# A change to a kernel

A Trainium2 kernel in raw Bass. Each change is traced through the code before it is run; then its result is given, and at the end why.

## The inputs

From the reference program:

~~~python
kernel_name = 'mk_metaformer_d4_conv_nchw512_r4_8f98a1'
~~~

The reference program's inputs, by name, type and shape:

~~~text
x: float32 [2, 128, 48, 48]
L0_conv_gn_w: float32 [128]
L0_conv_gn_b: float32 [128]
L0_conv_qkv_w: float32 [384, 128, 3, 3]
L0_conv_qkv_b: float32 [384]
L0_conv_scale: float32 [8]
L0_conv_out_w: float32 [128, 128, 3, 3]
L0_conv_out_b: float32 [128]
L0_ffn_gate_w: float32 [128, 8]
L0_ffn_w1: float32 [8, 128, 512]
L0_ffn_b1: float32 [8, 512]
L0_ffn_w2: float32 [8, 512, 128]
L0_ffn_b2: float32 [8, 128]
L0_ffn_ln_g: float32 [128]
L0_ffn_ln_b: float32 [128]
L1_conv_Wq: float32 [16, 128]
L1_conv_bq: float32 [16]
L1_conv_Wk: float32 [16, 128]
L1_conv_bk: float32 [16]
L1_conv_Wv: float32 [128, 128]
L1_conv_bv: float32 [128]
L1_ffn_Wr: float32 [128, 8]
L1_ffn_br: float32 [8]
L1_ffn_W1: float32 [8, 128, 512]
L1_ffn_b1: float32 [8, 512]
L1_ffn_W2: float32 [8, 512, 128]
L1_ffn_b2: float32 [8, 128]
L2_conv_conv_w: float32 [32, 128, 1, 1]
L2_conv_conv_b: float32 [32]
L2_conv_conv_k_w: float32 [1, 2, 1, 1]
L2_conv_conv_k_b: float32 [1]
L2_conv_conv_k2_w: float32 [1, 2, 1, 1]
L2_conv_conv_k2_b: float32 [1]
L2_conv_conv_kernel_w: float32 [25, 1, 1, 1]
L2_conv_conv_kernel_b: float32 [25]
L2_conv_conv_kernel2_w: float32 [9, 1, 1, 1]
L2_conv_conv_kernel2_b: float32 [9]
L2_conv_adap_bias: float32 [32]
L2_conv_atrous_bias: float32 [32]
L2_conv_fuse_w: float32 [128, 64, 1, 1]
L2_conv_fuse_b: float32 [128]
L2_ffn_weight: float32 [128, 128]
L2_ffn_bias: float32 [128]
L3_conv_dw_w: float32 [128, 1, 3, 3]
L3_conv_dw_b: float32 [128]
L3_conv_bn1_g: float32 [128]
L3_conv_bn1_b: float32 [128]
L3_conv_bn1_m: float32 [128]
L3_conv_bn1_v: float32 [128]
L3_conv_pw_w: float32 [128, 128, 1, 1]
L3_conv_pw_b: float32 [128]
L3_conv_bn2_g: float32 [128]
L3_conv_bn2_b: float32 [128]
L3_conv_bn2_m: float32 [128]
L3_conv_bn2_v: float32 [128]
L3_ffn_router_w: float32 [128, 8]
L3_ffn_w1: float32 [8, 128, 256]
L3_ffn_w2: float32 [8, 256, 128]
L3_ffn_w3: float32 [8, 128, 256]
~~~

## The kernel

This version passes the check below. Parts that the changes do not touch are left out, as marked.

~~~python
import math
import concourse.bass as bass
from concourse import mybir
from concourse.alu_op_type import AluOpType as ALU
from contextlib import ExitStack
F32 = mybir.dt.float32
F32R = mybir.dt.float32r
BF16 = mybir.dt.bfloat16
I32 = mybir.dt.int32
ACT = mybir.ActivationFunctionType
AX = mybir.AxisListType
ds = bass.ds
B, C, H, W = 2, 128, 48, 48
ROWS = B * H
TR = 8
T = TR * W
NT = ROWS // TR
TB = H // TR
NTOK = ROWS * W
NC = NTOK // 128
CH = T // 128
# ... lines 22 to 24 left out
E = 8
QY, QX = 3, 8
WY, WX = QY + 6, QX + 6
# ... lines 28 to 36 left out
PARTS = {1: 2, 2: 3}
JUDGED = C + E
TILES = {top: (top * (NTOK // PARTS[top]) + E * 127) // 128 for top in (1, 2)}
SLOTS = {top: -(-TILES[top] // GROUP) * GROUP for top in (1, 2)}
# ... lines 41 to 58 left out
PARAMS = Params([
    ("identity", 128), ("ones", 128), ("group_mean", 128),
    ("earlier", 128), ("tile_number", SLOTS[2]), ("order", E), ("lower", E * E),
# ... lines 62 to 73 left out
class Stage:
    def __init__(self, nc, name):
        self.nc, self.name, self.sems, self.ctx = nc, name, [], ExitStack()
    def sb(self, name, shape, dt=F32):
        return self.ctx.enter_context(self.nc.sbuf_tensor(f"{self.name}_{name}", shape, dt))
    def ps(self, name, shape=(128, 512), dt=F32):
        return self.ctx.enter_context(self.nc.psum_tensor(f"{self.name}_{name}", list(shape), dt))
    def sem(self, name):
        s = self.nc.alloc_semaphore(f"{self.name}_{name}")
        self.sems.append(s)
        return s
    def __enter__(self):
        return self
    def __exit__(self, *error):
        if error[0] is None:
            self.nc.clear_and_free_semaphores(self.sems)
            self.nc.all_engine_barrier()
            self.ctx.close()
def rows48(ap):
    return ap.rearrange("p (r w) -> p r w", w=W)
def chunk(tensor, n):
    return tensor[:, :, :].rearrange("p r w -> p (r w)")[:, n * 128:(n + 1) * 128]
def along(ap, n):
# ... lines 97 to 103 stand in the diff
        stats = s.sb("stats", [128, NC, 6])
        total, apart, squared, var, shifted, inv_var = (s.sb(n, [128, NC]) for n in ("total", "apart", "squared", "var", "shifted", "inv_var"))
        scale, shift = s.sb("scale", [128, NC]), s.sb("shift", [128, NC])
        normed = [s.sb(f"normed{u}", [128, CH, C]) for u in range(HELD)]
        turned = [s.ps(f"turned{u}") for u in range(2)]
        back = [s.ps(f"back{u}") for u in range(HELD)]
        rows_turned, copied, measured, step, root_in, root_out, scale_ready = map(
            s.sem, ("rows_turned", "copied", "measured", "step", "root_in", "root_out", "scale_ready"))
        normed_by_dve, normed_by_act, turned_back, stored = map(s.sem, ("normed_by_dve", "normed_by_act", "turned_back", "stored"))
        by_dve, by_act = range(CH - 1), range(CH - 1, CH)
# ... lines 114 to 124 stand in the diff
                        last = pe.transpose(turned[t % 2][:, j * 128:(j + 1) * 128], chunk(X, t * CH + j), P("identity"))
                    last.then_inc(rows_turned, 1)
                for t in range(NT):
                    pe.wait_ge(normed_by_dve, t + 1)
                    pe.wait_ge(normed_by_act, t + 1)
                    if t >= HELD:
                        pe.wait_ge(stored, t - HELD + 1)
                    for j in range(CH):
                        last = pe.transpose(back[t % HELD][:, j * 128:(j + 1) * 128], normed[t % HELD][:, j, :], P("identity"))
                    last.then_inc(turned_back, 1)
            @block.scalar
            def _(act):
# ... lines 137 to 144 left out
                for t in range(NT + LAG):
                    if t < NT:
# ... lines 147 to 152 left out
                    k = t - LAG
                    if k >= 0:
                        act.wait_ge(turned_back, k + 1)
                        act.activation(out_tile(k), rows48(back[k % HELD][:, 0:T]), ACT.Copy).then_inc(stored, 1)
# ... lines 157 to 162 stand in the diff
                        last = dve.bn_stats(stats[:, n, :], rows[:, n, :])
                last.then_inc(measured, 1)
                dve.wait_ge(measured, 1)
                link(dve.tensor_tensor(total[:, :], stats[:, :, 1], stats[:, :, 4], ALU.add))
# ... lines 167 to 170 left out
                link(dve.tensor_scalar(shifted[:, :], squared[:, :], 1 / C, eps, ALU.mult, ALU.add))
# ... lines 172 to 189 left out
def group_norm(nc, P, XN, high, low, full, weights, weights_high, weights_low, weights_loaded, tables, tables_rounded, tables_loaded, clears, cleared):
    with Stage(nc, "gn") as s:
# ... lines 192 to 198 left out
        step, moments_ready, grouped_ready, inv_ready, rstd_ready, affine_ready, weights_split, second_ready = map(
            s.sem, ("step", "moments_ready", "grouped_ready", "inv_ready", "rstd_ready", "affine_ready", "weights_split", "second_ready"))
        side_rounded = s.sem("side_rounded")
        def inside(image, b):
            return image[:, b * PW + 1:b * PW + 1 + H, 1:1 + W]
        with nc.Block() as block:
            @block.sync
            def _(sp):
                for target, source in clears:
                    sp.dma_start(target, source).then_inc(cleared, 16)
            @block.gpsimd
            def _(pool):
                clear_padding(pool, high)
                clear_padding(pool, low)
                pool.wait_ge(tables_loaded, 32)
                for rounded in tables_rounded:
                    last = pool.memset(rounded[:, :, :].bitcast(F32), 0.0)
                last.then_inc(side_rounded, 1)
                pool.wait_ge(side_rounded, 1)
                for rounded, given in zip(tables_rounded, tables):
                    last = pool.tensor_copy(rounded[0:1 + QY + QX, :, :], given[:, :, :])
                last.then_inc(side_rounded, 1)
                pool.wait_ge(side_rounded, 2)
                pool.tensor_scalar(tables_rounded[1][0:1, :, :], P("scale", rows=1).rearrange("p (h a) -> p h a", a=1)
                                   .broadcast_to([1, NH, NQ]), -1.0, None, ALU.mult)
                pool.wait_ge(weights_split, 1)
                pool.tensor_tensor(weights_low, weights, weights_high, ALU.subtract)
            @block.vector
            def _(dve):
# ... lines 228 to 252 left out
                dve.tensor_tensor(inside(low, 1), full[:, H:2 * H, :], inside(high, 1), ALU.subtract)
            @block.tensor
            def _(pe):
                pe.wait_ge(moments_ready, 1)
                pe.matmul(grouped[:, 0:2 * B], P("group_mean"), moments[:, :, :].rearrange("p b s -> p (b s)"),
                          start=True, stop=True).then_inc(grouped_ready, 1)
            @block.scalar
            def _(act):
                act.wait_ge(weights_loaded, 32)
                act.activation(weights_high, weights, ACT.Copy).then_inc(weights_split, 1)
                act.wait_ge(inv_ready, 1)
                act.activation(rstd[:, :], inv[:, :], ACT.Sqrt).then_inc(rstd_ready, 1)
# ... lines 265 to 271 stand in the diff
    HELD = 3
    QS = 3
    with Stage(nc, "l0") as s:
        strip = [s.sb(f"strip{k}", [128, QY, W]) for k in range(2)]
        with ExitStack() as early:
            def of_early(n, shape, dt=F32):
                return early.enter_context(nc.sbuf_tensor(f"l0_{n}", shape, dt, side="right"))
# ... lines 279 to 282 left out
            parts = [of_early(f"parts{k}", [128, 2, QY * W], F32R) for k in range(2)]
# ... lines 284 to 294 left out
        scores = [s.ps(f"scores{u}") for u in range(2)]
# ... lines 296 to 298 left out
        conv_ready, conv_used, skipped, step = map(s.sem, ("conv_ready", "conv_used", "skipped", "step"))
        squared, summed, inv_ready, factor_ready, scaled = (
            [s.sem(f"{n}{m}") for m in range(2)] for n in ("squared", "summed", "inv_ready", "factor_ready", "scaled"))
        prepared, weights_rounded, weights_split = map(s.sem, ("prepared", "weights_rounded", "weights_split"))
        zeroed = [s.sem(f"zeroed{k}") for k in range(QS)]
        queries_loaded = [s.sem(f"queries_loaded{k}") for k in range(QS)]
        parts_rounded, parts_split, keys_rounded, keys_split, values_staged = map(
            s.sem, ("parts_rounded", "parts_split", "keys_rounded", "keys_split", "values_staged"))
        scored, exped, v_turned, v_ready, mixed_ready, sums_inverted, own_ready, normed_ready, o_turned, o_stored, strip_rounded, strip_split = map(
            s.sem, ("scored", "exped", "v_turned", "v_ready", "mixed_ready", "sums_inverted", "own_ready", "normed_ready",
                    "o_turned", "o_stored", "strip_rounded", "strip_split"))
        out_ready, out_used, out_step = map(s.sem, ("out_ready", "out_used", "out_step"))
        images = (Q, K, V)
        END = 12 * 6.2 + 2.0
        def x_ready(engine, n):
            engine.wait_ge(out_used, n + 1)
        OC, STEPS = 6.2, 3
# ... lines 316 to 318 left out
        def send_paced(engine, move):
            if move == 0:
                engine.wait_ge(out_step, STEPS * 7)
        following, loads = follow(Lead(judge_at, 2, (OC * 7 - 0.2, OC * 11 - 0.2), 2, END, 0, OC * 7 + 1.0, 1.3), x_ready, send_paced)
# ... lines 323 to 333 left out
        def windows(image, n):
            at = n % UPS * 2
            first, second = (min(max(bx * QX - 3, 0), W - WX) for bx in (at, at + 1))
# ... lines 337 to 348 left out
        with nc.Block() as block:
            @block.sync
            def _(sp):
                for k in range(STRIPS):
                    if k < QS:
                        sp.wait_ge(zeroed[k], 1)
                    else:
                        sp.wait_ge(scored, (k - QS + 1) * UPS)
                    sp.wait_ge(parts_split, k + 1)
                    for h in range(NH):
                        part = slice(h * DH, (h + 1) * DH)
                        sp.dma_start(queries[k % QS][part, h, :, :].bitcast(F32), parts[k % 2][part, :, :].bitcast(F32)).then_inc(queries_loaded[k % QS], 16)
                sp.wait_ge(o_turned, UNITS)
                for target, source, arrived in loads:
                    sp.dma_start(target, source).then_inc(arrived, 16)
                following.engines.sync.run(END)
            @block.gpsimd
            def _(pool):
# ... lines 367 to 389 left out
                for m in range(2):
                    pool.wait_ge(scaled[m], NT)
# ... lines 392 to 395 left out
                for n in range(HELD, UNITS):
                    stage(n)
                    k = n // UPS
                    if n % UPS == 0 and k <= 9:
                        pool.wait_ge(weights_rounded, 1)
                        pool.tensor_tensor(wout_low[:, k - 1, :], wout[:, k - 1, :], wout_high[:, k - 1, :], ALU.subtract).then_inc(weights_split, 1)
# ... lines 402 to 409 left out
            def _(pe):
# ... lines 411 to 418 left out
                def sum_heads(m, t):
# ... lines 420 to 422 left out
                    pe.matmul(lengths[m][:, 0:T], P("same_head"), squares[m][:, :, :].rearrange("p r w -> p (r w)"), start=True, stop=True).then_inc(summed[m], 1)
# ... lines 424 to 439 left out
                def turn_values(n):
# ... lines 441 to 444 left out
                    elif n == 1:
                        pe.wait_ge(inv_ready[1], NT)
# ... lines 447 to 449 left out
                def weigh(n):
# ... lines 451 to 455 left out
                    else:
                        pe.wait_ge(conv_used, NT * 3)
# ... lines 458 to 462 left out
                def turn(n):
# ... lines 464 to 467 left out
                    for g in range(2):
                        target = turned_o[u][:, 0:2 * HG * NQ].rearrange("c (r g x) -> c r g x", g=2, x=QX)[:, :, g, :]
                        last = pe.transpose(target, normed[u][:, g, :], P("identity", rows=HG * NQ, width=HG * NQ))
                    last.then_inc(o_turned, 1)
                def convolve_out(t):
                    b, i = t // TB, t % TB
                    pe.wait_ge(strip_split, b * SPI + min(i * TR + TR, H - 1) // QY + 1)
                    if t >= 2:
                        pe.wait_ge(out_used, t - 1)
                    for k, (tap, w, x) in enumerate(out_of):
                        row = b * PW + i * TR + tap // 3
                        last = pe.matmul(rows48(scores[t % 2][:, 0:T]), w[:, tap, :], x[:, row:row + TR, tap % 3:tap % 3 + W],
                                         start=k == 0, stop=k == len(out_of) - 1)
                        if k % (len(out_of) // STEPS) == 0:
# ... lines 482 to 487 stand in the diff
                        convolve(t, c, 0, HALF)
                        if c > 0:
                            sum_heads(c - 1, t)
# ... lines 491 to 507 left out
            def _(act):
                act.preload_act_table(ACT.Sqrt)
                def evacuate(t, c):
                    act.wait_ge(conv_ready, t * 3 + c + 1)
                    act.activation(images[c][:, rows_of(t), :], rows48(conv[c][:, 0:T]), ACT.Identity, bias=P("qkv_b", first=c, width=1)).then_inc(conv_used, 1)
# ... lines 513 to 515 left out
                def round_queries(k):
# ... lines 517 to 519 left out
                    act.activation(parts[k % 2][:, 0, :], strip_of(Q, k), ACT.Copy).then_inc(parts_rounded, 1)
                def round_strip(k):
                    act.wait_ge(o_stored, (k + 1) * UPS)
                    act.activation(padded_rows(high, k), strip[k % 2][:, :, :], ACT.Copy).then_inc(strip_rounded, 1)
# ... lines 524 to 535 left out
                for n in range(UNITS):
# ... lines 537 to 540 left out
                    act.activation(probs[u][:, :, :, :].rearrange("k g p q -> k (g p q)"), scores[u][0:KEYS, 0:2 * NH * NQ], ACT.Exp).then_inc(exped, 1)
# ... lines 542 to 544 left out
                    if n == 0:
                        act.activation(wout_high, wout[:, :, :], ACT.Copy).then_inc(weights_rounded, 1)
# ... lines 547 to 554 left out
            def _(dve):
                link = Chain(dve, step)
                def square(m, t):
                    dve.wait_ge(conv_used, t * 3 + m + 1)
                    dve.tensor_tensor(squares[m][:, :, :], images[m][:, rows_of(t), :], images[m][:, rows_of(t), :], ALU.mult).then_inc(squared[m], 1)
                def invert(m, t):
                    dve.wait_ge(summed[m], t + 1)
                    link(dve.tensor_scalar(factor[m][:, :, :], rows48(lengths[m][:, 0:T]), 1e-6, None, ALU.add))
                    dve.reciprocal(factor[m][:, :, :], factor[m][:, :, :]).then_inc(inv_ready[m], 1)
                def scale(m, t):
                    dve.wait_ge(factor_ready[m], t + 1)
                    dve.tensor_tensor(images[m][:, rows_of(t), :], images[m][:, rows_of(t), :], squares[m][:, :, :], ALU.mult).then_inc(scaled[m], 1)
                def round_keys(n):
# ... lines 568 to 570 left out
                    dve.tensor_copy(held(keys[n % HELD][:, 0, :, :]), windows(K, n)).then_inc(keys_rounded, 1)
# ... lines 572 to 585 left out
                def gather(n):
                    u, k = n % 2, n // UPS
                    dve.wait_ge(o_turned, n + 1)
                    if n % UPS == 0 and k >= 2:
                        dve.wait_ge(strip_split, k - 1)
# ... lines 591 to 597 stand in the diff
                    scale(0, t)
                    if t == NT - 3:
                        dve.memset(queries[0][:, :, :, :].bitcast(F32), 0.0).then_inc(zeroed[0], 1)
                    if t == NT - 2:
# ... lines 602 to 612 left out
                def additions():
                    for t in range(NT):
                        yield OC * t + OC - 0.2
                        dve.wait_ge(out_ready, t + 1)
                        dve.scalar_tensor_tensor(X[:, rows_of(t), :], rows48(scores[t % 2][:, 0:T]), P("out_b"), X[:, rows_of(t), :], ALU.add, ALU.add).then_inc(out_used, 1)
                following.engines.vector.alongside(additions(), END)
class Programs:
    def __init__(self, *programs):
        self.due = []
        for number, program in enumerate(programs):
            self.advance(number, program)
    def advance(self, number, program):
        time = next(program, None)
        if time is not None:
            self.due.append((time, number, program))
    def run(self, until=math.inf):
        while self.due:
            entry = min(self.due, key=lambda entry: entry[0:2])
            if entry[0] >= until:
                return
            self.due.remove(entry)
            self.advance(*entry[1:])
    def alongside(self, program, until):
        for time in program:
            self.run(min(time, until))
        self.run(until)
# ... lines 639 to 642 left out
class Lead:
    def __init__(self, judge_at, parts, rank_at, banks, end, sends_from, send_at, send_gap):
        self.judge_at, self.parts, self.rank_at, self.banks, self.end = judge_at, parts, rank_at, banks, end
        self.sends_from, self.send_at, self.send_gap = sends_from, send_at, send_gap
class Mixture:
    def __init__(self, allocate, banks, engines, finish, rows_copied, slots_ready):
# ... lines 649 to 655 stand in the diff
    TP = NP // CH
    tiles = TILES[top]
    groups = SLOTS[top] // G
    HID = 256 if gated_unit else 512
    HC = HID // 128
    OWN = w_in.shape[1] // E
    SENT = 1.3 * NP * top
    COST = 1.45 if gated_unit else 1.95
    led = lead.parts if lead else 0
    turned_banks = lead.banks if lead else 2
    from_end = lead.end + 1.0 if lead else 0.0
# ... lines 667 to 675 left out
    PACED = 2 * (parts - 1) * MOVES
    first_move = lead.sends_from if lead else 0
    def begun(move):
        half = PACED // 2
# ... lines 680 to 683 left out
    def fetched_at(b, i):
        if b == parts - 1:
            return expert_at[b] + tiles * COST + 6.0 + i * SENT / TP
        return max(expert_at[b + 1] + 6.0, expert_at[0] + begun((parts - 1 + b) * MOVES + i * MOVES // TP) * COST) + 2.0
    s = Stage(nc, name)
    both = range(parts)
# ... lines 690 to 693 left out
    logits, below_peak, left, near, place, pick, peak, best, behind, summed, weight, counted = ({} for _ in range(12))
    tiles_of, starts, ends, lower, slot, slot_at, past, passed, code, codes = ({} for _ in range(10))
    x_in, xg, own, gated, h, y, turned, x_turned, pre, out = ([] for _ in range(10))
    def allocate(b, sb):
# ... lines 698 to 711 left out
        lower[b] = sb(f"{name}_lower{b}", [128, E, E])
        past[b] = sb(f"{name}_past{b}", [1, groups * G, E])
# ... lines 714 to 718 left out
    rows_turned, rows_copied, x_turned_ready, xg_ready, own_ready, pre_ready, gate_ready, h_ready, out_ready, y_ready, back_turned, added = map(
        s.sem, ("rows_turned", "rows_copied", "x_turned_ready", "xg_ready", "own_ready", "pre_ready", "gate_ready", "h_ready",
                "out_ready", "y_ready", "back_turned", "added"))
    measured, root_in, root_out, scale_ready, tokens_ready, kept_ready, picked, ranked, slots_ready, codes_ready, exp_in, exp_out, landed, mixing, step = (
# ... lines 723 to 728 stand in the diff
    def per_token(ap):
        return along(ap, E)
    def every(ap, n):
# ... lines 732 to 734 left out
    def placed(b):
        return (out[1] if apart_placed(b) else turned[0])[:, 0:(NP + 1) * E]
# ... lines 737 to 740 left out
    def expert_of(engine, b):
        held = {}
        def load(m):
            g = m // G
            if g not in held:
                held.clear()
                held[g] = engine.value_load(codes[b][0:1, ds(g, 1)], min_val=0, max_val=E ** (2 * G) - 1)
        def expert(m):
            first = next(iter(held))
            return (held[first] >> (3 * (m - first * G))) & (E - 1)
        return load, expert
    def tensor_program(pe):
        def part(b):
# ... lines 754 to 766 left out
            pe.wait_ge(rows_copied, (b + 1) * TP)
# ... lines 768 to 775 left out
            load, expert = expert_of(pe, b)
            for r in range(-2, tiles + 2):
                yield expert_at[b] + r * COST
                n = b * tiles + r
                if 0 <= r + 2 < tiles:
# ... lines 781 to 785 left out
                    pe.transpose(x_turned[n % 2][:, 0:128], x_in[g % XIN][:, a, :], P("identity")).then_inc(x_turned_ready, 1)
# ... lines 787 to 809 left out
            for i in range(TP):
                yield fetched_at(b, i + 1) + (4 if b == parts - 1 else 8)
                n = b * TP + i
                if i == 0:
                    pe.wait_ge(slots_ready[parts - 1], top)
                if n >= 2:
                    pe.wait_ge(added, n - 1)
# ... lines 817 to 892 left out
    def vector_program(dve):
        def part(b):
# ... lines 895 to 984 left out
            load, expert = expert_of(dve, b)
            for r in range(-2, tiles + 2):
# ... lines 987 to 1005 left out
                elif 0 <= r - 2 < tiles:
                    u, a = b * groups + (r - 2) // G, (r - 2) % G
                    dve.wait_ge(out_ready, n - 2 + 1)
                    if u >= 2:
                        dve.wait_ge(stored[u % 2], u // 2 * 16)
                    dve.tensor_tensor(y[u % 2][:, a, :], out[n % 2][:, 0:C], b2[:, ds(expert(r - 2) * C, C)], ALU.add).then_inc(y_ready, 1)
            for i in range(TP + 1):
# ... lines 1013 to 1028 left out
                if i >= 1:
                    n = b * TP + i - 1
                    dve.wait_ge(back_turned, n + 1)
                    dve.tensor_tensor(tile(X, n), tile(X, n), rows48(turned[n % 2][:, 0:T]), ALU.add).then_inc(added, 1)
        return Programs(*[part(b) for b in both])
    def gpsimd_program(pool):
# ... lines 1035 to 1041 left out
        def fetch(b, n, k):
            if n == 0 and k == 0:
                last = (b + 1) * groups
                pool.wait_ge(landed[b], 16 * NP * top)
                for u in range(2):
                    pool.wait_ge(stored[u], (last + 1 - u) // 2 * 16)
            pool.indirect_dma_start((tokens[b] if k == 0 else others[b])[:, n, :], None, results[b],
                                    bass.IndirectOffsetOnAxis(ap=slot_at[b][k][:, n:n + 1], axis=0)).then_inc(fetched[b][n // CH], 16)
        def moves():
            yield sent_at
            pool.wait_ge(*slots_cleared)
# ... lines 1053 to 1072 left out
    def sync_program(sp):
        def fetch(b):
            for i in range(groups):
                yield expert_at[b] + max((i - 2) * G, i * 0.1 - 2) * COST
                g = b * groups + i
                if i == 0:
                    sp.wait_ge(landed[b], 16 * NP * top)
                if g >= XIN:
                    sp.wait_ge(x_turned_ready, until(g - XIN))
                sp.dma_start(x_in[g % XIN][:, :, :], of_group(slots[b], i)).then_inc(x_loaded[g % XIN], 16)
        def store(b):
            for i in range(groups):
                yield expert_at[b] + (i + 1) * G * COST + 5
# ... lines 1086 to 1097 stand in the diff
        with s:
            for b in range(led, parts):
                allocate(b, lambda n, shape, dt=F32: s.ctx.enter_context(nc.sbuf_tensor(n, shape, dt)))
            x_in[:] = [s.sb(f"x_in{u}", [128, G, C]) for u in range(XIN)]
            xg[:] = [s.sb(f"xg{u}", [128, 128]) for u in range(RING)]
            own[:] = [s.sb(f"own{u}", [128, OWN]) for u in range(RING)]
            if gated_unit:
# ... lines 1105 to 1107 left out
            turned[:], out[:], x_turned[:], pre[:] = ([s.ps(f"{n}{u}") for u in range(2)] for n in ("turned", "out", "x_turned", "pre"))
            with nc.Block() as block:
                @block.tensor
                def _(pe):
                    engines.tensor.run()
                @block.scalar
                def _(act):
                    engines.scalar.run()
                @block.vector
                def _(dve):
                    engines.vector.run()
                @block.gpsimd
                def _(pool):
                    engines.gpsimd.run()
# ... lines 1122 to 1127 stand in the diff
    KC = KEYS // 128
    GROUPS = KEYS // T
    GS = B * GROUPS
    PIECES = 5
# ... lines 1132 to 1135 left out
    SCORES = 2
    RING = 6
    with Stage(nc, "at") as s:
        q, k = (s.sb(n, [STK, NTOK], F32R) for n in ("q", "k"))
        v = s.sb("v", [128, NC, VC])
        with ExitStack() as first:
            high = [first.enter_context(nc.sbuf_tensor(f"at_high{m}", [128, T], F32R)) for m in range(2)]
        probs = [s.sb(f"probs{r}", [128, T]) for r in range(RING)]
        projected, copied, proj_used, valued, values_used = map(s.sem, ("projected", "copied", "proj_used", "valued", "values_used"))
# ... lines 1145 to 1152 left out
        scores = [s.ps(f"scores{u}") for u in range(SCORES)]
# ... lines 1154 to 1156 left out
        q_staged, sampled_ready, sampled_used, peaks_ready, peaks_turned, peaks_staged, scored, exped, mixed_ready, normed_ready, mix_turned, added, step = map(
            s.sem, ("q_staged", "sampled_ready", "sampled_used", "peaks_ready", "peaks_turned", "peaks_staged", "scored", "exped",
                    "mixed_ready", "normed_ready", "mix_turned", "added", "step"))
        peak_step, inv_ready = s.sem("peak_step"), s.sem("inv_ready")
        PERIOD, STEP = 22.5, 1.25
        END = PERIOD * GS
        TP, SENDS = GROUPS, 9 * KC + 12
# ... lines 1164 to 1179 left out
        def x_ready(engine, n):
            g = GROUPS + n // TP * 4 + n % TP // 2
            if g < GS:
                engine.wait_ge(added, g - 1 + 1 + 2)
        def bank_taken(engine, g):
# ... lines 1185 to 1188 left out
            elif g > GROUPS + 3:
                engine.wait_ge(following.rows_copied, TP + 2 * (g - GROUPS - 4) + 2)
        def send_paced(engine, move):
# ... lines 1192 to 1194 left out
        with nc.Block() as block:
            @block.gpsimd
            def _(pool):
                pool.wait_ge(proj_used, 1)
                pool.tensor_copy(staged[0][:, :], q[:, 0:T]).then_inc(q_staged, 1)
                pool.wait_ge(proj_used, 2 * NT)
                def stage(g, u, b, after):
                    yield planned(g, -0.5)
                    if after is not None:
                        pool.wait_ge(scored, g * KC + SCORES)
                        pool.tensor_copy(staged[1 - u][:, :], q[:, ds((g + 1) * T, T)]).then_inc(q_staged, 1)
                following.engines.gpsimd.alongside(groups(pool, stage), END)
# ... lines 1207 to 1279 left out
            def _(act):
                act.preload_act_table(ACT.Exp)
                act.sem_inc(exped, SCORES)
                for t in range(NT):
                    for m, (out, bias) in enumerate(((q, "bq"), (k, "bk"))):
                        act.wait_ge(projected, 2 * t + m + 1)
                        if t:
                            act.wait_ge(proj_used, 2 * t - 1 + m)
                        act.activation(high[m][0:STK, :], proj[m][0:STK, 0:T], ACT.Identity, bias=P(bias, rows=STK))
                        act.activation(out[:, t * T:(t + 1) * T], proj[m][0:STK, 0:T], ACT.Identity, bias=P(bias, rows=STK)).then_inc(copied, 1)
                def body(g, u, b, after):
                    for n in range(KC):
                        yield planned(g, n)
                        act.wait_ge(scored, g * KC + n + 1 + SCORES)
                        act.wait_ge(mixed_ready, g * KC + n + 1)
                        act.activation(probs[n % RING][:, :], scores[n % SCORES][:, 0:T], ACT.Exp).then_inc(exped, 1)
                following.engines.scalar.alongside(groups(act, body), END)
# ... lines 1297 to 1366 left out
def dynamic_conv(nc, P, XN, X, padded):
    TAPS = 10
    CM = 32
    with Stage(nc, "dc") as s:
# ... lines 1371 to 1374 left out
        sums, mean, g = (s.sb(n, [128, B]) for n in ("sums", "mean", "g"))
# ... lines 1376 to 1388 left out
        def copy_of_f(t, j):
            b, i = t // TB, t % TB
            row = b * PF + i * TR + 2
            first = 1 if j == 3 else 0
# ... lines 1393 to 1395 left out
        with nc.Block() as block:
            @block.gpsimd
            def _(pool):
                for row, rows in ((0, 2), (PF - 2, 4), (2 * PF - 2, 2)):
                    pool.memset(F[:, row:row + rows, :], 0.0).then_inc(zeroed, 1)
                for b in range(B):
                    for first, last in ((0, 2), (W - 1, PF)):
                        pool.memset(F[:, b * PF + 2:(b + 1) * PF - 2, first:last], 0.0).then_inc(zeroed, 1)
                clear_padding(pool, padded.XP)
# ... lines 1405 to 1437 left out
            def _(act):
                def take(t):
                    act.wait_ge(pre_ready, t + 1)
                    for j in range(2):
                        target, first = copy_of_f(t, j)
# ... lines 1443 to 1474 left out
            def _(dve):
                link = Chain(dve, step)
                def take(t):
                    dve.wait_ge(pre_ready, t + 1)
                    for j in range(2, 4):
                        target, first = copy_of_f(t, j)
# ... lines 1481 to 1537 left out
                    dve.tensor_scalar(padded.diagonal[:, tap, :], P("identity"), P("dw_w", first=tap, width=1), None, ALU.mult)
# ... lines 1539 to 1546 left out
def quantised(nc, P, U, X):
    with Stage(nc, "qf") as s:
        sums, totals = s.sb("sums", [128, 2]), s.sb("totals", [128, 2])
# ... lines 1550 to 1558 left out
            def _(pe):
                pe.wait_ge(sums_ready, 1)
                pe.matmul(sums_ps[:, 0:2], P("ones"), sums[:, :], start=True, stop=True).then_inc(totals_ready, 1)
                pe.wait_ge(weight_ready, 1)
                with pe.Fori(0, NT // 2) as i:
                    for u in range(2):
                        t = i * 2 + u
                        pe.wait_ge(y_ready, t + 1)
                        pe.matmul(rows48(product[u][:, 0:T]), weight[:, :], tile(U, t), start=True, stop=True).then_inc(product_ready, 1)
            @block.scalar
            def _(act):
                act.preload_act_table(ACT.Sign)
                act.sem_inc(y_ready, FREE)
                act.wait_ge(shifted_ready, 1)
                act.activation(sign[:, :], shifted[:, :], ACT.Sign).then_inc(sign_ready, 1)
                with act.Fori(0, NT // 2) as i:
                    for u in range(2):
                        t = i * 2 + u
                        act.wait_ge(product_ready, t + 1)
                        act.wait_ge(y_used, t + 1)
                        act.activation(y[u][:, :, :], rows48(product[u][:, 0:T]), ACT.Identity, bias=P("b2f")).then_inc(y_ready, 1)
# ... lines 1580 to 1615 left out
def pruned(nc, P, X, padded):
    XP, diagonal, gain, shift = padded.XP, padded.diagonal, padded.gain, padded.shift
    HALVES = 2
    HR = H // HALVES
    with Stage(nc, "pr") as s:
# ... lines 1621 to 1630 left out
        with nc.Block() as block:
            @block.tensor
            def _(pe):
                def convolve(i):
                    if i >= 2:
                        pe.wait_ge(conv_used, i - 1)
                    for tap in range(9):
                        row = PW + i * TR + tap // 3
                        last = pe.matmul(rows48(conv[i % 2][:, 0:T]), diagonal[:, tap, :], XP[:, row:row + TR, tap % 3:tap % 3 + W], start=tap == 0, stop=tap == 8)
                    last.then_inc(conv_ready, 1)
                def mix(b):
                    pe.wait_ge(weight_ready, b + 1)
                    for t in range(b * TB, (b + 1) * TB):
                        if t >= 2:
                            pe.wait_ge(mixed_used, t - 1)
                        pe.matmul(rows48(mixed[t % 2][:, 0:T]), weight[:, b, :], tile(H1, t), start=True, stop=True).then_inc(mixed_ready, 1)
                for i in range(FIRST):
                    convolve(i)
                mix(0)
                for i in range(FIRST, TB):
                    convolve(i)
                mix(1)
            @block.scalar
            def _(act):
                def spread(i):
                    act.wait_ge(conv_ready, i + 1)
                    act.activation(tile(H1, TB + i), rows48(conv[i % 2][:, 0:T]), ACT.Relu, bias=shift[:, 0:1], scale=gain[:, 0:1]).then_inc(conv_used, 1)
# ... lines 1658 to 1661 left out
                def finish(b):
                    for t in range(b * TB, (b + 1) * TB):
                        act.wait_ge(mixed_ready, t + 1)
                        act.activation(tile(H1, t), rows48(mixed[t % 2][:, 0:T]), ACT.Relu, bias=shift[:, 1:2], scale=gain[:, 1:2]).then_inc(mixed_used, 1)
# ... lines 1666 to 1676 left out
            def _(dve):
# ... lines 1678 to 1680 left out
                def gather(k):
                    first, last = k * HR, (k + 1) * HR
# ... lines 1683 to 1697 left out
                def finish(b):
                    for t in range(b * TB, (b + 1) * TB):
                        dve.wait_ge(mixed_used, t + 1)
                        last = take_peak(1, t)
                    link(last)
                    choose(1, b, 0.001)
                    dve.scalar_tensor_tensor(image(X, b), image(H1, b), keep[:, 1, b:b + 1], image(X, b), ALU.mult, ALU.add)
# ... lines 1705 to 1721 left out
                finish(1)
def build(nc, x, params, masks, query_side, wqkv_in, wout_in, w1_0, w2_0, b2_0, w1_1, w2_1, b2_1, w13_3, w2_3, out):
    IN, OUT, BESIDE = E * (512 + 4), E * 512, E * C
    slots, results = ([nc.dram_tensor(f"{n}{b}", (SLOTS[2] * 128, C), F32, kind="Internal").ap() for b in range(max(PARTS.values()))] for n in ("slots", "results"))
    with ExitStack() as ctx:
        sb = lambda name, shape, dt=F32: ctx.enter_context(nc.sbuf_tensor(name, shape, dt))
        X = sb("X", [128, ROWS, W])
        U = sb("U", [128, ROWS, W])
        params_sb = sb("params_sb", [128, PARAMS.width])
        judge = {layer: sb(f"judge_{layer}", [128, JUDGED]) for layer in (0, 1, 3)}
# ... lines 1732 to 1780 stand in the diff
                ("high", [128, B * PW, PW]), ("low", [128, B * PW, PW]), ("wqkv_high", [128, 9, 3 * C]), ("wqkv_low", [128, 9, 3 * C])))
            with ExitStack() as given:
# ... lines 1783 to 1789 stand in the diff
                            for b in range(max(PARTS.values()))], slots_cleared)
            convolved = layer.enter_context(ExitStack())
            Q, K = (convolved.enter_context(nc.sbuf_tensor(n, [128, ROWS, W], F32, side="right")) for n in ("Q", "K"))
            in_a = out_a = beside_a = first = None
            weights_a, first_lead, loads_b = ctx.enter_context(ExitStack()), ctx.enter_context(ExitStack()), []
            def experts_1(lead, x_ready, send_paced):
                nonlocal in_a, out_a, beside_a, first
                in_a, out_a, beside_a = (weights_a.enter_context(nc.sbuf_tensor(n, [128, width], F32, side="right")) for n, width in (
                    ("in_a", IN), ("out_a", OUT), ("beside_a", BESIDE)))
                first = mixture(nc, P, "m1", X, U, 1e-5, judge[0], router_bias[:, :], 2, False, in_a[:, :], out_a, beside_a, ACT.Gelu, (loaded_0, 48),
                                loads_b, slots, cleared, results, earlier, ones, second=1e-5, lead=lead, x_ready=x_ready, send_paced=send_paced)
# ... lines 1801 to 1807 stand in the diff
            loads_b.extend([(in_b[:, :], w1_1, loaded_1), (out_b[:, :], w2_1, loaded_1), (beside_b[:, :], b2_1, loaded_1)])
            first.finish()
            first_lead.close()
            weights_a.close()
            in_3, out_3 = (ctx.enter_context(nc.sbuf_tensor(n, [128, width], F32, side="right")) for n, width in (("in_3", OUT), ("out_3", OUT // 2)))
            layer_norm(nc, P, "ln2", X, 1e-6, lambda t: tile(U, t))
            third = None
            def experts_3(lead, x_ready, send_paced):
                nonlocal third
                third = mixture(nc, P, "m3", X, U, 1e-5, judge[1], P("br"), 1, False, in_b[:, :], out_b, beside_b, ACT.Gelu, (loaded_1, 48),
                                [(in_3[:, :], w13_3, loaded_3), (out_3[:, :], w2_3, loaded_3)],
                                slots, cleared, results, earlier, ones, lead=lead, x_ready=x_ready, send_paced=send_paced)
# ... lines 1820 to 1822 left out
            attention(nc, P, U, X, experts_3)
            third.finish()
        layer_norm(nc, P, "ln4", X, 1e-6, lambda t: tile(U, t))
# ... lines 1826 to 1828 left out
        dynamic_conv(nc, P, U, X, padded)
        layer_norm(nc, P, "ln5", X, 1e-5, lambda t: tile(U, t))
        quantised(nc, P, U, X)
        layer_norm(nc, P, "ln6", X, 1e-6, lambda t: padded.XP[:, t // TB * PW + 1 + t % TB * TR:t // TB * PW + 1 + t % TB * TR + TR, 1:1 + W])
# ... lines 1833 to 1846 stand in the diff
    groups = lambda n: np.kron(np.eye(128 // n, dtype=f), np.ones((n, n), f))
    tap5, tap3 = np.zeros((4, 32, 10), f), np.zeros((4, 32, 10), f)
    tap5[:, :, 0:5] = 1
# ... lines 1850 to 1918 left out
        for v, first in enumerate((0, block, length - block)):
# ... lines 1920 to 1936 left out
def _inputs(given):
# ... lines 1938 to 1950 left out
    masks, query_side = _window_masks()
# ... lines 1952 to 1969 left out
~~~

## The check

Each version is built for the chip and then run in the instruction-level simulator with its race detector on. The run must end, and the outputs must be finite and agree with the reference within bounds. A version can fail by a data race, a semaphore race, a deadlock, NaN or inf, wrong values, a read of memory that it has not written, or a refusal by the build. The simulator fills memory that was never written with NaN and refuses most reads of bytes that still belong to an earlier tile.

## Change 1, to the kernel above

~~~diff
--- before.py
+++ after.py
@@ -97,7 +97,7 @@
     return ap.rearrange("p (a b) -> p a b", b=1).broadcast_to([ap.shape[0], ap.shape[1], n])
 def tile(tensor, t):
     return tensor[:, ds(t * TR, TR), :]
-def layer_norm(nc, P, name, X, eps, out_tile, loads=()):
+def layer_norm(nc, P, name, X, eps, out_tile, loads=(), first_loads=None, x_ready=None, all_loaded=None, zeros=None):
     HELD = 4
     with Stage(nc, name) as s:
         rows = s.sb("rows", [128, NC, C])
@@ -114,11 +114,17 @@
         with nc.Block() as block:
             @block.sync
             def _(sp):
+                if first_loads:
+                    first_loads(sp)
                 for target, source, arrived in loads:
                     sp.dma_start(target, source).then_inc(arrived, 16)
+                if all_loaded:
+                    sp.wait_ge(all_loaded, 16)
             @block.tensor
             def _(pe):
                 for t in range(NT):
+                    if x_ready:
+                        x_ready(pe, t)
                     if t >= 2:
                         pe.wait_ge(copied, t - 1)
                     for j in range(CH):
@@ -157,6 +163,8 @@
             @block.vector
             def _(dve):
                 link = Chain(dve, step)
+                if zeros is not None:
+                    dve.memset(zeros, 0.0)
                 for t in range(NT):
                     dve.wait_ge(copied, t + 1)
                     for n in range(t * CH, (t + 1) * CH):
@@ -265,7 +273,7 @@
                 act.wait_ge(affine_ready, 1)
                 act.activation(full[:, H:2 * H, :], XN[:, H:2 * H, :], ACT.Identity, bias=shift[:, 1:2], scale=gain[:, 1:2])
                 act.activation(inside(high, 1), XN[:, H:2 * H, :], ACT.Identity, bias=shift[:, 1:2], scale=gain[:, 1:2]).then_inc(second_ready, 1)
-def attention_layer(nc, P, high, low, wqkv_high, wqkv_low, wout, masks, query_side, V, Q, K, X, release, follow):
+def attention_layer(nc, P, high, low, wqkv_high, wqkv_low, wout, masks, query_side, V, Q, K, X, release, follow, judge_sums, judge_parts, judge_tables):
     STRIPS = B * SPI
     UPS = NBLK // 2
     UNITS = STRIPS * UPS
@@ -482,6 +490,8 @@
                             last.then_inc(out_step, 1)
                     last.then_inc(out_ready, 1)
                 for t in range(NT):
+                    if t == 1:
+                        judge_sums(pe, scores[0])
                     for c in range(3):
                         if t > 0:
                             pe.wait_ge(conv_used, (t - 1) * 3 + c + 1)
@@ -591,7 +601,10 @@
                     at = n % UPS * 2 * QX
                     dve.tensor_reduce(strip[k % 2][:, :, at:at + 2 * QX],
                                       turned_o[u][:, 0:2 * HG * NQ].rearrange("c (h y x) -> c y x h", h=HG, y=QY), AX.X, ALU.add).then_inc(o_stored, 1)
+                judge_parts(dve)
                 for t in range(NT):
+                    if t == 2:
+                        judge_tables(dve, scores[0])
                     square(0, t)
                     invert(0, t)
                     square(1, t)
@@ -649,7 +662,7 @@
         self.allocate, self.banks, self.engines, self.finish = allocate, banks, engines, finish
         self.rows_copied, self.slots_ready = rows_copied, slots_ready
 def mixture(nc, P, name, X, room, eps, judge, bias, top, renormalise, w_in, w_out, b2, act_func, weights_loaded, loads, slots, slots_cleared, results,
-            earlier, ones, second=None, gated_unit=False, lead=None, x_ready=None, send_paced=None):
+            earlier, ones, second=None, gated_unit=False, lead=None, x_ready=None, send_paced=None, output=None):
     G = GROUP
     parts = PARTS[top]
     NP = NC // parts
@@ -723,6 +736,7 @@
         [s.sem(f"{n}{b}") for b in both] for n in (
             "measured", "root_in", "root_out", "scale_ready", "tokens_ready", "kept_ready", "picked", "ranked", "slots_ready",
             "codes_ready", "exp_in", "exp_out", "landed", "mixing", "step"))
+    delivered = s.sem("delivered")
     x_loaded = [s.sem(f"x_loaded{u}") for u in range(XIN)]
     stored = [s.sem(f"stored{u}") for u in range(2)]
     fetched = [[s.sem(f"fetched{b}{i}") for i in range(TP)] for b in both]
@@ -1086,12 +1100,17 @@
                 g = b * groups + i
                 sp.wait_ge(y_ready, until(g))
                 sp.dma_start(of_group(results[b], i), y[g % 2][:, :, :]).then_inc(stored[g % 2], 16)
+        def deliver():
+            for n in range(NT if output is not None else 0):
+                yield fetched_at(n // TP, n % TP + 1) + 5.0
+                sp.wait_ge(added, n + 1)
+                sp.dma_start(output[:, n // TB, n % TB * T:(n % TB + 1) * T], tile(X, n).rearrange("p r w -> p (r w)")).then_inc(delivered, 16)
         def load():
             yield lead.end if lead else 0.0
             for n, (target, source, arrived) in enumerate(loads):
                 yield lead.end + 16.0 * n + 20.0 if lead else 0.0
                 sp.dma_start(target, source).then_inc(arrived, 16)
-        return Programs(load(), *[program(b) for b in both for program in (fetch, store)])
+        return Programs(deliver(), load(), *[program(b) for b in both for program in (fetch, store)])
     engines = Engines(tensor=tensor_program(nc.tensor), scalar=scalar_program(nc.scalar), vector=vector_program(nc.vector),
                       gpsimd=gpsimd_program(nc.gpsimd), sync=sync_program(nc.sync))
     def finish():
@@ -1122,6 +1141,8 @@
                 @block.sync
                 def _(sp):
                     engines.sync.run()
+                    if output is not None:
+                        sp.wait_ge(delivered, 16 * NT)
     return Mixture(allocate, banks, engines, finish, rows_copied, slots_ready)
 def attention(nc, P, XN, X, follow):
     KEYS = H * W
@@ -1732,49 +1753,55 @@
         router_bias = sb("router_bias", [128, E])
         zeros = sb("zeros", [128, C])
         earlier, ones = (sb(n, [128, 128], BF16) for n in ("earlier", "ones"))
-        loaded, conv_loaded, masks_loaded, loaded_0, loaded_1, loaded_3, slots_cleared = map(
-            nc.alloc_semaphore, ("loaded", "conv_loaded", "masks_loaded", "loaded_0", "loaded_1", "loaded_3", "slots_cleared"))
+        conv_loaded, masks_loaded, loaded_0, loaded_1, loaded_3, slots_cleared = map(
+            nc.alloc_semaphore, ("conv_loaded", "masks_loaded", "loaded_0", "loaded_1", "loaded_3", "slots_cleared"))
         def P(name, rows=128, first=0, width=None):
             at, w = PARAMS[name]
             return params_sb[0:rows, at + first:at + first + (width or w - first)]
         def images(tensor):
             return tensor[:, :, :].rearrange("p (b r) w -> p b (r w)", b=B)
-        with Stage(nc, "given") as s:
-            parts = s.sb("parts", [128, 4, E])
-            sums = s.ps("sums")
-            params_loaded, parts_ready, summed = map(s.sem, ("params_loaded", "parts_ready", "summed"))
-            with nc.Block() as block:
-                @block.sync
-                def _(sp):
-                    sp.dma_start(params_sb[:, :], params).then_inc(params_loaded, 16)
-                    sp.dma_start(images(X), x.rearrange("b c h w -> c b (h w)")).then_inc(loaded, 16)
-                    sp.wait_ge(loaded, 16)
-                @block.tensor
-                def _(pe):
-                    pe.wait_ge(parts_ready, 1)
-                    pe.matmul(sums[:, 0:4 * E], P("ones"), parts[:, :, :].rearrange("p k e -> p (k e)"), start=True, stop=True).then_inc(summed, 1)
-                @block.vector
-                def _(dve):
-                    dve.memset(zeros[:, :], 0.0)
-                    dve.wait_ge(params_loaded, 16)
-                    dve.tensor_copy(parts[:, 1, :], P("gate_1"))
-                    dve.tensor_copy(parts[:, 2, :], P("gate_3"))
-                    dve.tensor_scalar(parts[:, 0, :], P("gate_0"), P("ln_g"), None, ALU.mult)
-                    dve.tensor_scalar(parts[:, 3, :], P("gate_0"), P("ln_b"), None, ALU.mult).then_inc(parts_ready, 1)
-                    for layer in (0, 1, 3):
-                        dve.tensor_copy(judge[layer][:, 0:C], P("identity"))
-                    dve.tensor_copy(earlier[:, :], P("earlier"))
-                    dve.tensor_copy(ones[:, :], P("ones"))
-                    dve.wait_ge(parts_ready, 1)
-                    dve.wait_ge(summed, 1)
-                    dve.tensor_copy(router_bias[:, :], sums[:, 3 * E:4 * E])
-                    for k, layer in enumerate((0, 1, 3)):
-                        dve.scalar_tensor_tensor(judge[layer][:, C:JUDGED], sums[:, k * E:(k + 1) * E], -1.0 / C, parts[:, k, :], ALU.mult, ALU.add)
+        PIECES = 4
+        piece_loaded = [nc.alloc_semaphore(f"piece_loaded{k}") for k in range(PIECES)]
+        identity_loaded, params_loaded, parts_ready, summed = map(
+            nc.alloc_semaphore, ("identity_loaded", "params_loaded", "parts_ready", "summed"))
+        IDENTITY = PARAMS["identity"][1]
+        def load_inputs(sp):
+            sp.dma_start(params_sb[:, 0:IDENTITY], params[:, 0:IDENTITY]).then_inc(identity_loaded, 16)
+            half = H // 2
+            for k in range(PIECES):
+                b, first = k // 2, k % 2 * half
+                sp.dma_start(X[:, b * H + first:b * H + first + half, :].rearrange("p r w -> p (r w)"),
+                             x[b, :, first:first + half, :].rearrange("c h w -> c (h w)")).then_inc(piece_loaded[k], 16)
+            sp.dma_start(params_sb[:, IDENTITY:], params[:, IDENTITY:]).then_inc(params_loaded, 16)
+        def piece_ready(pe, t):
+            if t == 0:
+                pe.wait_ge(identity_loaded, 16)
+            if t % (TB // 2) == 0:
+                pe.wait_ge(piece_loaded[t // (TB // 2)], 16)
+        def judge_sums(pe, bank):
+            pe.wait_ge(parts_ready, 1)
+            pe.matmul(bank[:, 0:4 * E], P("ones"), parts[:, :, :].rearrange("p k e -> p (k e)"), start=True, stop=True).then_inc(summed, 1)
+        def judge_parts(dve):
+            dve.tensor_copy(parts[:, 1, :], P("gate_1"))
+            dve.tensor_copy(parts[:, 2, :], P("gate_3"))
+            dve.tensor_scalar(parts[:, 0, :], P("gate_0"), P("ln_g"), None, ALU.mult)
+            dve.tensor_scalar(parts[:, 3, :], P("gate_0"), P("ln_b"), None, ALU.mult).then_inc(parts_ready, 1)
+        def judge_tables(dve, bank):
+            for layer in (0, 1, 3):
+                dve.tensor_copy(judge[layer][:, 0:C], P("identity"))
+            dve.tensor_copy(earlier[:, :], P("earlier"))
+            dve.tensor_copy(ones[:, :], P("ones"))
+            dve.wait_ge(parts_ready, 1)
+            dve.wait_ge(summed, 1)
+            dve.tensor_copy(router_bias[:, :], bank[:, 3 * E:4 * E])
+            for k, layer in enumerate((0, 1, 3)):
+                dve.scalar_tensor_tensor(judge[layer][:, C:JUDGED], bank[:, k * E:(k + 1) * E], -1.0 / C, parts[:, k, :], ALU.mult, ALU.add)
         cleared = (slots_cleared, 16 * max(PARTS.values()))
         with ExitStack() as layer:
             lsb = lambda name, shape, dt=F32, side="left": layer.enter_context(nc.sbuf_tensor(name, shape, dt, side=side))
             flat = lambda w: w[:, :, :].rearrange("p a b -> p (a b)")
             wout = lsb("wout", [128, 9, C])
+            parts = lsb("parts", [128, 4, E])
             masks_sb = lsb("masks_sb", [128, 9, KEYS], F32R)
             query_side_sb = lsb("query_side_sb", [128, NH, NQ], F32R)
             high, low, wqkv_high, wqkv_low = (lsb(name, shape, F32R) for name, shape in (
@@ -1783,7 +1810,8 @@
                 wqkv, masks_in, side_in, full = (given.enter_context(nc.sbuf_tensor(name, shape, F32, side="right")) for name, shape in (
                     ("wqkv", [128, 27 * C]), ("masks_in", [1 + QY + QX, 9, KEYS]), ("side_in", [1 + QY + QX, NH, NQ]), ("full", [128, ROWS, W])))
                 layer_norm(nc, P, "ln0", X, 1e-6, lambda t: tile(U, t), loads=[(wqkv[:, :], wqkv_in, conv_loaded), (flat(wout), wout_in, conv_loaded),
-                                                            (masks_in[:, :, :], masks, masks_loaded), (side_in[:, :, :], query_side, masks_loaded)])
+                                                            (masks_in[:, :, :], masks, masks_loaded), (side_in[:, :, :], query_side, masks_loaded)],
+                           first_loads=load_inputs, x_ready=piece_ready, all_loaded=params_loaded, zeros=zeros[:, :])
                 group_norm(nc, P, U, high, low, full, wqkv[:, :], flat(wqkv_high), flat(wqkv_low), conv_loaded,
                            (masks_in, side_in), (masks_sb, query_side_sb), masks_loaded,
                            [(slots[b].rearrange("(a p) c -> p a c", p=128), zeros[:, :].rearrange("p (a c) -> p a c", a=1).broadcast_to([128, SLOTS[2], C]))
@@ -1801,7 +1829,8 @@
                 for b in range(lead.parts):
                     first.allocate(b, lambda n, shape, dt=F32: first_lead.enter_context(nc.sbuf_tensor(n, shape, dt, side="right")))
                 return first, [(in_a[:, :], w1_0, loaded_0), (out_a[:, :], w2_0, loaded_0), (beside_a[:, :], b2_0, loaded_0)]
-            attention_layer(nc, P, high, low, wqkv_high, wqkv_low, wout, masks_sb, query_side_sb, U, Q, K, X, convolved.close, experts_1)
+            attention_layer(nc, P, high, low, wqkv_high, wqkv_low, wout, masks_sb, query_side_sb, U, Q, K, X, convolved.close, experts_1,
+                            judge_sums, judge_parts, judge_tables)
         with ExitStack() as until_3:
             in_b, out_b, beside_b = (until_3.enter_context(nc.sbuf_tensor(n, [128, width], F32)) for n, width in (
                 ("in_b", IN), ("out_b", OUT), ("beside_b", BESIDE)))
@@ -1833,14 +1862,7 @@
         pruned(nc, P, X, padded)
         tail.close()
         mixture(nc, P, "m7", X, U, 1e-5, judge[3], None, 2, True, in_3[:, :], out_3, None, ACT.Silu, (loaded_3, 32), [],
-                slots, cleared, results, earlier, ones, gated_unit=True).finish()
-        with Stage(nc, "store") as s:
-            stored = s.sem("stored")
-            with nc.Block() as block:
-                @block.sync
-                def _(sp):
-                    sp.dma_start(out.rearrange("b c h w -> c b (h w)"), images(X)).then_inc(stored, 16)
-                    sp.wait_ge(stored, 16)
+                slots, cleared, results, earlier, ones, gated_unit=True, output=out.rearrange("b c h w -> c b (h w)")).finish()
 def _pack(given):
     import numpy as np
     f = np.float32
~~~

### Trace

1. The hunks, in order.
- `layer_norm` gains `first_loads`, `x_ready`, `all_loaded`, `zeros`: SP loads and a final wait, a PE wait per `t`, a DVE memset of `zeros`.
- `attention_layer` gains `judge_sums(pe, scores[0])` at `t == 1`, `judge_parts(dve)` before the loop, `judge_tables(dve, scores[0])` at `t == 2`.
- `mixture` gains `output`, the semaphore `delivered`, the SP program `deliver()` and a final wait for `16 * NT`.
- `build` drops the stage "given" and `loaded`; it adds `piece_loaded[0..3]`, `identity_loaded`, `params_loaded`, `parts_ready`, `summed`; `parts` becomes an SBUF tensor of `layer`.
- The stage "store" is removed; m7 writes `out`.

2. Constants: ROWS 96, T 384, NT 12, TB 6, NC 36, CH 3. For m7, top 2 gives parts 3, NP 12, TP 4, so parts × TP = 12 = NT.

3. Do the pieces cover X before PE reads it? Piece k writes rows `b * H + first` onward, 24 rows: 0–23, 24–47, 48–71, 72–95. `piece_ready` waits when `t % 3 == 0`: t=0 on piece 0, t=3 on piece 1, t=6 on piece 2, t=9 on piece 3. Trip t reads tokens t·384 to t·384+383, rows 8t to 8t+7. Trip 2 reads rows 16–23, trip 3 rows 24–31, trip 11 rows 88–95. Each piece has its own semaphore and one DMA, so 16 has one meaning. PE has waited on all four before the stage's barrier, which covers later readers of X.

4. Parameters. "identity" is first in `PARAMS`, width 128, so `params_sb[:, 0:128]` is what `P("identity")` names; PE waits `identity_loaded` at t=0. The rest is closed by `sp.wait_ge(all_loaded, 16)` and then `all_engine_barrier()` in `__exit__`. The printed ln0 lines read no other parameter; lines 137–152 and 167–189 are left out.

5. `zeros` is written by `dve.memset(zeros, 0.0)` in ln0 and read by the `clears` DMAs in `group_norm`, one barrier later. Nothing in ln0's printed lines touches it. `parts` is 4 × 8 × 4 = 128 bytes per partition, too small to sum.

6. `parts` in `attention_layer`. The functions `judge_parts` and `judge_sums` close over `build`'s `parts`, assigned by `lsb` before the call; the list `parts` inside `attention_layer` is a different scope. Four DVE writes go to four disjoint slices, the last with `then_inc(parts_ready, 1)`; PE waits `parts_ready >= 1`, and `judge_tables` waits on it too before reading `parts[:, k, :]`. The Trainium skill, page "PSUM — Partial Sum Buffer", calls the VectorE queue strict FIFO and says an update attached to an instruction fires on its completion. The matmul has fp32 operands in SBUF and 32 output columns in one bank, which is legal.

7. Deadlock? `judge_parts` runs before any DVE wait in the printed order, so PE's wait at t=1 is met. DVE's wait on `summed` at t=2 needs PE to reach the start of t=1, which needs only work of trip 0. No cycle forms.

8. The bank `scores[0]`. PE writes columns 0–31 at t=1; DVE reads them at t=2 with four instructions, none carrying an increment. Can PE's first score matmul into `scores[0]` overtake those reads? SP issues the query DMAs of k=0 after `sp.wait_ge(zeroed[k], 1)`, and `zeroed[0]` is raised by DVE's memset at `t == NT - 3` = 9, after the reads in the FIFO queue. The score matmul's wait on `queries_loaded` is in left-out lines, as is any use of `scores[0]` during the convolution trips. `convolve_out` writes the bank far later, behind `strip_split`. The printed lines show no overlap.

9. `judge`, `router_bias`, `earlier`, `ones` now lose the barrier of "given". Their first readers belong to m1, which runs inside the same stage through `following.engines`. PE's m1 part sits after the attention units, and `x_ready` waits `out_used >= n + 1`, raised by DVE's `additions()`, which come after t=2 in DVE's queue. That chain orders the tables before PE's use. DVE's own reads come many semaphore-linked instructions later.

10. `deliver()` data. For n=0: wait `added >= 1`, read `tile(X, 0)`, write image 0, columns 0–383. For n=7: image 1, columns 384–767, rows 56–63 of X, which is image 1 rows 8–15. For n=11: image 1, columns 1920–2303. The writer is `dve.tensor_tensor(tile(X, n), ...).then_inc(added, 1)` with `n = b * TP + i - 1`, one writer, one increment per tile. The destinations are disjoint. `delivered` is waited on only at the full 16 × 12 = 192, so sharing it among twelve DMAs in flight is sound; the wait precedes `clear_and_free_semaphores`.

11. Does `added >= n + 1` name tile n? PE's loop yields at `fetched_at(b, i + 1) + 8` for b = 0, 1 and `+ 4` for b = 2, and waits `added >= n - 1`, which only works if the increments come in order of n. For b < 2, `fetched_at` rises with `(parts - 1 + b) * MOVES + i * MOVES // TP`; for b = 2 it lies after the last expert tile. DVE's yield times are in lines 1013–1028, left out.

12. Can `sp.wait_ge(added, n + 1)` block SP before a DMA that the addition needs? SP waits at time `fetched_at + 5`; PE turns tile n back at `fetched_at + 8` for b < 2. PE first issues everything planned before +8, including expert steps that wait on `x_loaded` and, through DVE, on `stored`. SP loads group i at `expert_at + (i - 2) * G * COST`, two groups ahead of PE's use at about `(i * G - 2) * COST`: a lead of (2G − 2) × 1.45. A load planned just after +5 is first needed at +5 plus that lead, which passes +8 when G ≥ 3 (5.8) and is 2.9 for G = 2.

13. The stores. Group u is stored at `(u + 1) * G * COST + 5`. DVE waits on it when it starts group u+2, at `r - 2 = (u + 2) * G`, time `((u + 2) * G + 2) * COST`. The gap is 1.45G − 2.1: 3.7 for G = 4, 9.5 for G = 8. DVE adds tile n on trip i+1 of its loop, after `back_turned`, so at +8 or a little later. If DVE plans the addition more than that gap after +5, a store blocked behind the delivery would close a cycle. `GROUP` and DVE's times are left out; `codes` is bounded by `E ** (2 * G) - 1`, which does not fix G. The cycle cannot be shown from the printed lines. For b = 2 all stores are planned by about `tiles * COST + G * COST + 5`, near or before the first delivery at `tiles * COST + 11 + SENT / TP`, with SENT / TP = 7.8.

14. Removed waits. `loaded` is replaced by step 3, `params_loaded` by step 4, `stored` by step 10. With `output` None, `deliver()` yields nothing and `advance` drops it, so m1 and m3 keep their order.

15. Weighing. No printed line yields a certain fault. The open risk is the cycle of steps 12–13, a possible deadlock that depends on unseen times; below it stands an unseen use of `scores[0]`. The riskiest new access is the delivery's read of `tile(X, n)`, closed by `sp.wait_ge(added, n + 1)`. The forecast is a pass, with a deadlock as the likeliest alternative.

Verdict before the run: it passes the check (chance of passing: 62 in 100).

### Result

The version deadlocked.

~~~text
DeadlockException: Deadlock detected!
simulate(): machine quiescent with 5 timeline(s) still parked — deadlock:
  Core 0: PE waits for SP, SP waits for DVE, DVE waits for ACT, ACT waits for PE.
  The program has branches, so an instruction said to be still to come may never run.
  Core 0: PE is stuck at I-29149 (EventSemaphore, just before kernel.py:800): m7_x_loaded1 (Sem118) is 80 and must be >= 96. SP I-33826 (DMACopy, kernel.py:1096) would add 16, but comes 2 instructions after I-33823, where SP is stuck; 2 more instructions would add to it.
  Core 0: SP is stuck at I-33823 (DMACopy, kernel.py:1107): m7_added (Sem188) is 1 and must be >= 2. DVE I-32639 (TensorTensor, kernel.py:1046) would add 1, but comes 24 instructions after I-32586, where DVE is stuck; 10 more instructions would add to it.
  Core 0: DVE is stuck at I-32586 (EventSemaphore, just before kernel.py:1019): m7_gate_ready (Sem183) is 61 and must be >= 62. ACT I-30854 (Activation, kernel.py:892) would add 1, but comes 3 instructions after I-30850, where ACT is stuck; 31 more instructions would add to it.
  Core 0: ACT is stuck at I-30850 (EventSemaphore, just before kernel.py:886): m7_x_turned_ready (Sem179) is 62 and must be >= 63. PE I-29150 (Matmult, kernel.py:800) would add 1, but comes 1 instruction after I-29149, where PE is stuck; 30 more instructions would add to it.
  ... the rest is left out
~~~

## Trying a fix

Step 12 names this cycle: PE needs `m7_x_loaded1` 96 and sees 80; that load follows SP's delivery wait `m7_added` 2, at 1; DVE and ACT wait back to PE through `m7_gate_ready` and `m7_x_turned_ready`. Every delivery must follow the last load and store in SP's queue.

~~~diff
--- before.py
+++ after.py
@@ -1103,5 +1103,5 @@
         def deliver():
             for n in range(NT if output is not None else 0):
-                yield fetched_at(n // TP, n % TP + 1) + 5.0
+                yield max(fetched_at(n // TP, n % TP + 1) + 5.0, expert_at[parts - 1] + groups * G * COST + 6.0)
                 sp.wait_ge(added, n + 1)
                 sp.dma_start(output[:, n // TB, n % TB * T:(n % TB + 1) * T], tile(X, n).rearrange("p r w -> p (r w)")).then_inc(delivered, 16)
~~~

The last store is planned at `expert_at[parts - 1] + groups * G * COST + 5`, every load earlier, so a delivery at 6.0 or later holds back neither. Loads and stores return to their passing order, and tiles still go out one by one behind `added`. The count stays 192. The risk left is a fault hidden behind the deadlock, such as the unseen use of `scores[0]` or a late parameter; that weighs little, since the run reached m7. Chance of passing: 88 in 100.

The patched version passed the check.

The run confirms that the deadlock is gone and that the check passes, though the patched version was not run on a chip. The patch adds more order than needed. "Every delivery must follow the last load and store" is too strong: it must follow only those that its addition needs. The eight deliveries with b < 2 give up their overlap with the experts. That the last store of part 2 is planned after every other load and store rests on the left-out `expert_at`.

## Why change 1 failed

A wait must not stand in a queue ahead of an instruction that its producer needs; the code and the message give this rule. In the kernel before the change SP never waited on `added` there, and the final store came after a barrier. The Trainium skill, page "DMA: Bandwidth & Descriptors", puts the wait on the issuing sequencer before dispatch, so a chip would hang too (not run).

The trace in hindsight. Step 12 asked the right question but answered it with a false lead: "SP loads group i at `expert_at + (i - 2) * G * COST`". It dropped the printed `max(..., i * 0.1 - 2)`. For `i = 0` and G ≥ 2 that gives −2 × COST, the planned time of PE's `r = -2`, so the first load of each part has no lead and (2G − 2) × 1.45 does not hold there. `TILES[2]` is 4088 // 128 = 31, so 62 finished transposes likely place PE at the first tile of part 2. The step also measured against PE's "+8", although the window runs on to DVE's later addition.

The printed code showed a wait planned, for b < 2, 3 units before the PE turn that its producer waits for, and a load with no slack. Whether part 2's first load fell inside that window depended on `expert_at`, which is left out.

Step 13 timed the stores from the `elif` branch that reads `b2`, which is None in m7. The message does not show that cycle, and the patched version puts every delivery behind the stores. Step 15 named this kind of cycle as the open risk, but with the false lead of step 12 it ranked a pass above the deadlock.

To carry over. When a blocking wait is added to an engine whose stream is merged by planned times, check that it is planned after the instruction that raises it. If it is not, compute the slack of each instruction queued behind it from the full expression, first trips of each part included.
